# Rescheduling of the prologue's expert-weight splits on the Scalar and Vector engines

A Trainium2 kernel in raw Bass, reviewed for correctness before it was run.

## The reference

~~~python
import numpy as np
import jax
import jax.numpy as jnp
def _softmax(x, axis=-1):
    return jax.nn.softmax(x, axis=axis)
def _gelu(x):
    return jax.nn.gelu(x, approximate=True)
def _silu(x):
    return jax.nn.silu(x)
def _sigmoid(x):
    return jax.nn.sigmoid(x)
def _layernorm(x, axis=-1, eps=1e-05):
    m = jnp.mean(x, axis=axis, keepdims=True)
    v = jnp.var(x, axis=axis, keepdims=True)
    return (x - m) / jnp.sqrt(v + eps)
def _scatter_add(tgt, idx, src, axis=0):
    return tgt.at[idx].add(src)
def _segment_sum(src, seg, n):
    return jax.ops.segment_sum(src, seg, n)
kernel_name = 'mk_xattn_ffn_d1_seqx_r4_6feb5a'
def setup_inputs(seed: int=0):
    np.random.seed(seed)
    _w = jnp.asarray
    def _rec_inputs():
        import jax
        import jax.numpy as jnp
        _rk = jax.random.key(seed)
        x = -0.0003929 + 0.9999 * jax.random.normal(jax.random.fold_in(_rk, 1), (4, 1024, 256), jnp.float32)
        _lenS = 1024 - jax.random.randint(jax.random.fold_in(_rk, 7), (4,), 0, max(1, 1024 // 4) + 1, jnp.int32)
        _lenS2 = 154 - jax.random.randint(jax.random.fold_in(_rk, 8), (4,), 0, max(1, 154 // 4) + 1, jnp.int32)
        _ctx_1024P = jax.random.normal(jax.random.fold_in(_rk, 11), (4, 16, 256), jnp.float32)
        _ctx_1024c = jax.random.dirichlet(jax.random.fold_in(_rk, 511), 0.3 * jnp.ones((16,), jnp.float32), (4, 154))
        _ctx_1024t = jnp.einsum('bsk,bkd->bsd', _ctx_1024c, _ctx_1024P)
        _ctx_1024t = _ctx_1024t * jax.lax.rsqrt(jnp.mean(jnp.square(_ctx_1024t)) + 1e-12) * 0.953939
        ctx_1024 = 2.81802e-05 + 1.00001 * (_ctx_1024t + 0.3 * jax.random.normal(jax.random.fold_in(_rk, 611), (4, 154, 256), jnp.float32))
        _validS = jnp.arange(1024)[None, :] < _lenS[:, None]
        _validS2 = jnp.arange(154)[None, :] < _lenS2[:, None]
        _causal = jnp.tril(jnp.ones((1024, 1024), dtype=bool))
        mask_SxS2_bk0 = jnp.logical_not(jnp.broadcast_to(_validS2[0:1, :], (1024, 154)))
        return (x, ctx_1024, mask_SxS2_bk0)
    x, ctx_1024, mask_SxS2_bk0 = _rec_inputs()
    def _L0_xattn_setup():
        import jax, jax.numpy as jnp
        import numpy as np
        B, S, D = (8, 512, 256)
        key = jax.random.key(seed)
        ks = jax.random.split(key, 9)
        scale = 1.0 / np.sqrt(D)
        inp = {'query': jax.random.normal(ks[0], (B, S, D), dtype=jnp.float32), 'key': jax.random.normal(ks[1], (B, S, D), dtype=jnp.float32), 'value': jax.random.normal(ks[2], (B, S, D), dtype=jnp.float32), 'mask': jnp.tril(jnp.ones((S, S), dtype=bool)), 'Wq': jax.random.normal(ks[3], (D, D), dtype=jnp.float32) * scale, 'bq': jax.random.normal(ks[4], (D,), dtype=jnp.float32) * 0.02, 'Wk': jax.random.normal(ks[5], (D, D), dtype=jnp.float32) * scale, 'bk': jax.random.normal(ks[6], (D,), dtype=jnp.float32) * 0.02, 'Wv': jax.random.normal(ks[7], (D, D), dtype=jnp.float32) * scale, 'bv': jax.random.normal(ks[8], (D,), dtype=jnp.float32) * 0.02}
        return inp
    _L0_xattn_all = _L0_xattn_setup()
    _L0_xattn_in = {k: v for k, v in _L0_xattn_all.items() if k in ('Wq', 'bq', 'Wk', 'bk', 'Wv', 'bv')}
    del _L0_xattn_all
    def _L0_ffn_setup():
        import jax, jax.numpy as jnp
        import numpy as np
        B, L, D = (4, 256, 256)
        E, H, K = (16, 128, 8)
        EPS = 1e-12
        def _l2norm(v, axis=-1):
            n = jnp.sqrt(jnp.sum(v * v, axis=axis, keepdims=True))
            return v / jnp.maximum(n, EPS)
        if __name__ == '__main__':
            out = reference(**setup_inputs())
            print(out.shape)
        key = jax.random.key(seed)
        ks = jax.random.split(key, 8)
        s = lambda fan_in: 1.0 / np.sqrt(fan_in)
        return {'x': jax.random.normal(ks[0], (B, L, D), jnp.float32), 'gate_w': jax.random.normal(ks[1], (E, D), jnp.float32) * s(D), 'w_gate': jax.random.normal(ks[2], (E, D, H), jnp.float32) * s(D), 'w_up': jax.random.normal(ks[3], (E, D, H), jnp.float32) * s(D), 'w_down': jax.random.normal(ks[4], (E, H, D), jnp.float32) * s(H), 'sw_gate': jax.random.normal(ks[5], (D, H), jnp.float32) * s(D), 'sw_up': jax.random.normal(ks[6], (D, H), jnp.float32) * s(D), 'sw_down': jax.random.normal(ks[7], (H, D), jnp.float32) * s(H)}
    _L0_ffn_all = _L0_ffn_setup()
    _L0_ffn_in = {k: v for k, v in _L0_ffn_all.items() if k in ('gate_w', 'w_gate', 'w_up', 'w_down', 'sw_gate', 'sw_up', 'sw_down')}
    del _L0_ffn_all
    return {'x': x, 'ctx_1024': ctx_1024, 'mask_SxS2_bk0': mask_SxS2_bk0, 'L0_xattn_Wq': _L0_xattn_in['Wq'], 'L0_xattn_bq': _L0_xattn_in['bq'], 'L0_xattn_Wk': _L0_xattn_in['Wk'], 'L0_xattn_bk': _L0_xattn_in['bk'], 'L0_xattn_Wv': _L0_xattn_in['Wv'], 'L0_xattn_bv': _L0_xattn_in['bv'], 'L0_ffn_gate_w': _L0_ffn_in['gate_w'], 'L0_ffn_w_gate': _L0_ffn_in['w_gate'], 'L0_ffn_w_up': _L0_ffn_in['w_up'], 'L0_ffn_w_down': _L0_ffn_in['w_down'], 'L0_ffn_sw_gate': _L0_ffn_in['sw_gate'], 'L0_ffn_sw_up': _L0_ffn_in['sw_up'], 'L0_ffn_sw_down': _L0_ffn_in['sw_down']}
def reference(x, ctx_1024, mask_SxS2_bk0, L0_xattn_Wq, L0_xattn_bq, L0_xattn_Wk, L0_xattn_bk, L0_xattn_Wv, L0_xattn_bv, L0_ffn_gate_w, L0_ffn_w_gate, L0_ffn_w_up, L0_ffn_w_down, L0_ffn_sw_gate, L0_ffn_sw_up, L0_ffn_sw_down):
    import jax
    import jax.numpy as jnp
    def _L0_xattn_ref(query, key, value, mask, Wq, bq, Wk, bk, Wv, bv):
        import jax, jax.numpy as jnp
        import numpy as np
        B, S, D = (8, 512, 256)
        dk = Wq.shape[1]
        q = jnp.einsum('bsd,de->bse', query, Wq) + bq
        k = jnp.einsum('bsd,de->bse', key, Wk) + bk
        v = jnp.einsum('bsd,de->bse', value, Wv) + bv
        scores = jnp.einsum('bqd,bkd->bqk', q, k) / jnp.sqrt(jnp.asarray(dk, q.dtype))
        scores = jnp.where(mask, scores, jnp.asarray(-jnp.inf, scores.dtype))
        attn = jax.nn.softmax(scores, axis=-1)
        return jnp.einsum('bqk,bkd->bqd', attn, v)
    def _L0_ffn_ref(x, gate_w, w_gate, w_up, w_down, sw_gate, sw_up, sw_down):
        import jax, jax.numpy as jnp
        import numpy as np
        B, L, D = (4, 256, 256)
        E, H, K = (16, 128, 8)
        EPS = 1e-12
        def _l2norm(v, axis=-1):
            n = jnp.sqrt(jnp.sum(v * v, axis=axis, keepdims=True))
            return v / jnp.maximum(n, EPS)
        if __name__ == '__main__':
            out = reference(**setup_inputs())
            print(out.shape)
        b, l, d = x.shape
        xf = x.reshape(-1, d)
        logits = _l2norm(xf) @ _l2norm(gate_w).T
        scores = jax.nn.sigmoid(logits)
        topk_scores, topk_idx = jax.lax.top_k(scores, K)
        topk_w = topk_scores / jnp.sum(topk_scores, axis=-1, keepdims=True)
        combine = jnp.sum(jax.nn.one_hot(topk_idx, E, dtype=xf.dtype) * topk_w[..., None], axis=1)
        g = jnp.einsum('nd,edh->neh', xf, w_gate)
        u = jnp.einsum('nd,edh->neh', xf, w_up)
        y = jnp.einsum('neh,ehd->ned', jax.nn.silu(g) * u, w_down)
        routed = jnp.einsum('ned,ne->nd', y, combine)
        shared = jax.nn.silu(xf @ sw_gate) * (xf @ sw_up) @ sw_down
        return (routed + shared).reshape(b, l, d)
    x = x + _L0_xattn_ref(_layernorm(x, axis=-1), ctx_1024, ctx_1024, mask_SxS2_bk0, L0_xattn_Wq, L0_xattn_bq, L0_xattn_Wk, L0_xattn_bk, L0_xattn_Wv, L0_xattn_bv)
    x = x + _L0_ffn_ref(_layernorm(x, axis=-1), L0_ffn_gate_w, L0_ffn_w_gate, L0_ffn_w_up, L0_ffn_w_down, L0_ffn_sw_gate, L0_ffn_sw_up, L0_ffn_sw_down)
    return x
_drawn_inputs = setup_inputs
def setup_inputs(seed=0):
    import zlib
    import numpy as np
    out = dict(_drawn_inputs(seed))
    spreads = {}
    factors = {'L0_xattn_bq': 5.549, 'L0_xattn_bk': 8.0}
    for name, (base, spread) in spreads.items():
        noise = np.random.default_rng([zlib.crc32(name.encode()), seed]).standard_normal(out[name].shape)
        drawn = base * np.exp(spread * noise) if base else spread * noise
        out[name] = jnp.asarray(drawn.astype(out[name].dtype))
    for name, factor in factors.items():
        out[name] = (out[name] * factor).astype(out[name].dtype)
    return out
~~~

## The kernel before

This version passed the check below.

Parts that the change does not touch are left out, as marked.

~~~python
from contextlib import ExitStack
import concourse.bass as bass
from concourse import mybir
ALU = mybir.AluOpType
ACT = mybir.ActivationFunctionType
AX_X = mybir.AxisListType.X
F32 = mybir.dt.float32
F32R = mybir.dt.float32r
U32 = mybir.dt.uint32
U8 = mybir.dt.uint8
P = 128
LN_EPS = 1e-5
NORM_EPS = 1e-12
MASKED = -3e38
HI, LO = 0, 1
SPLIT_BY = {'A0': 1, 'A1': 2, 'exps': 3, 'probs': 6, 'V3': 6, 't2_hi': 8, 'tanh_scores': 10, 'tanh1': 12, 'hidden': 15, 'end': 17}
TURN_C0 = 0
WARM = 16
PE_AT = {'turn_x': (1.5, 1.5), 'scores': (3.5, 3.5), 'turn_p': (6.5, 6.5), 'attend': (8.5, 8.5), 'turn_ln2': (11.5, 11.5), 'logits': (13.5,), 'turn_z': (14.0,), 'turn_c': (15.5,)}
ACT_AT = {'t1_hi': (2.5, 2.5), 'exps': (4.5, 4.5), 'probs_hi': (7.5, 7.5), 't2_hi': (12.5, 12.5), 'read_z': (14.0,), 'tanh_scores': (14.5,), 'combine_rows': (16.5,)}
DVE_AT = {'ln1_stats': (0.5,), 'ln1_aggr': (0.5,), 'ln1_scale': (1.5, 1.5), 't1_lo': (2.5, 2.5), 'maxes': (4.5, 4.5), 'sum_reciprocal': (5.5,), 'probs_lo': (7.5, 7.5), 'residual': (9.5, 9.5), 'ln2_stats': (9.5,), 'ln2_aggr': (9.5,), 'ln2_scale': (10.5, 10.5), 't2_lo': (12.5, 12.5), 'sum_logits': (14.5,), 'top_eight': (15.5,), 'weights': (15.5,)}
POOL_AT = {'add_bias': (1.5,), 'ln1_std': (0.5,), 'ln2_std': (9.5,), 'inverse_norm': (10.5,)}
def xattn_moe_kernel(nc, x, ctx, mask, Wq, bq, Wk, bk, Wv, bv, gate_w, w_gate, w_up, w_down,
                     sw_gate, sw_up, sw_down, out):
    B, S, D = x.shape
    KEYS = ctx.shape[1]
    E, _, H = w_gate.shape
    TOK = 512
    TILES = TOK // P
    CHUNKS = B * S // TOK
    KD = D // P
    NE = E + 1
    TAIL = KEYS - P
    STACK = 96
    CKEYS = B * KEYS
    CT = -(-CKEYS // P)
    HALF = CKEYS // 2
    PAIRS = E // 2
    PLACES = 4
    WCOLS = 2 * KD * H + D
    UP0, DN0 = KD * H, 2 * KD * H
    SCALE = float(D) ** -0.5
    assert S == 2 * TOK and KD == 2 and H == P and 0 < TAIL <= 32 and E % 4 == 0 and NE % 2 == 1
    assert HALF <= 512 and CT * D + 2 * KD * CKEYS + D <= PLACES * 2 * TOK
    x_rows = x.rearrange("b s d -> (b s) d").rearrange("(c j p) d -> c p j d", p=P, j=TILES)
    c_rows = nc.dram_tensor("c_rows", [E, TOK], F32, kind="Internal").ap()
    out_rows = out.rearrange("b s d -> (b s) d").rearrange("(c j p) d -> c p j d", p=P, j=TILES)
    ctx_rows = ctx.rearrange("b s d -> (b s) d")
    with ExitStack() as stack:
        def sb(name, shape, dt=F32):
            return stack.enter_context(nc.sbuf_tensor(name, shape, dt))
        def sem(name):
            return stack.enter_context(nc.semaphore(name))
        W = sb("W", [P, NE, 2, WCOLS], F32R)
        A = sb("A", [P, B, KD, 2, KEYS], F32R)
        brow = sb("brow", [P, CKEYS])
        V = sb("V", [P, B, 2, D], F32R)
        Vtail = sb("Vtail", [STACK, B, D], F32R)
        G = sb("G", [P, KD, 2 * E], F32R)
        keep = sb("keep", [P, S // P, KEYS])
        ident = sb("ident", [P, P])
        minus_half = sb("minus_half", [P, TILES])
        xin = sb("xin", [P, TILES, D])
        x2 = sb("x2", [P, 2, TILES, D])
        xn = sb("xn", [P, TILES, D])
        xT = sb("xT", [P, 2, 2, KD, TOK], F32R)
        keepb = sb("keepb", [P, TILES, KEYS])
        att = sb("att", [P, TILES, KEYS])
        ptail = sb("ptail", [STACK, TOK], F32R)
        stats = sb("stats", [P, TILES, 6])
        meanvar = sb("meanvar", [P, TILES, 2])
        small = sb("small", [P, 12, TILES])
        var_eps, rstd, nmax, esum, rsum, rsq, nsq, inorm, ssum, srec = (small[:, i, :] for i in range(10))
        route = sb("route", [P, 4, TILES, E])
        z, score, rest, cw = (route[:, i] for i in range(4))
        top8 = sb("top8", [P, TILES, 8])
        cT = sb("cT", [P, TOK])
        cb = sb("cb", [P, PLACES, 2, TOK])
        hidden = sb("hidden", [P, 2, 2, TOK])
        ew = hidden[:, 0]
        h = hidden[:, 1]
        hs = sb("hs", [P, 2, 2, TOK], F32R)
        zT = sb("zT", [2 * E, TOK])
        STAGES = 3
        stage = sb("stage", [P, STAGES, WCOLS])
        cb_flat = cb[:].rearrange("p a b t -> p (a b t)")
        KD_KEYS = KD * CKEYS
        ctx_in = cb_flat[:, 0:CT * D].rearrange("p (t d) -> p t d", t=CT)
        wk_in = x2[:, 1, 0:KD, :]
        wq_in = x2[:, 0, 0:KD, :]
        wv_in = x2[:, 1, KD:2 * KD, :]
        ctxT = cb_flat[:, CT * D:CT * D + KD_KEYS].rearrange("p (k c) -> p k c", k=KD)
        wqT = hidden[:, 0, 0:KD, 0:D]
        KT = cb_flat[:, CT * D + KD_KEYS:CT * D + 2 * KD_KEYS].rearrange("p (k c) -> p k c", k=KD)
        bk_col = sb("bk_col", [P, KD])
        bq_col = sb("bq_col", [P, KD])
        bq_rep = hidden[:, 1, 0, 0:KD * P].rearrange("p (k m) -> p k m", k=KD)
        bv_row = hidden[0:1, 1, 1, 0:D]
        ones1 = sb("ones1", [1, P])
        gw_in = cb_flat[0:E, CT * D + 2 * KD_KEYS:CT * D + 2 * KD_KEYS + D]
        gw_n = zT[0:E, 0:D]
        gsq = sb("gsq", [E, 4])
        mask_in = cT[:].bitcast(U8)[:, 0:S // P * KEYS].rearrange("p (t k) -> p t k", k=KEYS)
        zero_keys = att[:, 0, :]
        def bank(name):
            return stack.enter_context(nc.psum_tensor(name, [P, 512], F32))
        gate_ps = [bank(f"gate_ps{i}") for i in range(2)]
        up_ps = [bank(f"up_ps{i}") for i in range(2)]
        y_ps = [bank(f"y_ps{i}") for i in range(2)]
        f_ps = [bank(f"f_ps{i}") for i in range(2)]
        v_ps = [up_ps, up_ps, gate_ps, gate_ps]
        (ctx_loaded, wk_loaded, wq_loaded, wv_loaded, bk_loaded, bq_loaded, gw_loaded, mask_loaded, x_loaded,
         stored, c_stored) = (
            sem(n) for n in ("ctx_loaded", "wk_loaded", "wq_loaded", "wv_loaded", "bk_loaded", "bq_loaded",
                             "gw_loaded", "mask_loaded", "x_loaded", "stored", "c_stored"))
        cb_loaded = [sem(f"cb_loaded{i}") for i in range(PLACES)]
        staged = [sem(f"staged{i}") for i in range(STAGES)]
        (consts_set, ctx_turned, ctxT_read, wq_turned, wqT_read, kt_made, kt_read, a_made, a_hi, a_lo, brow_made,
         brow_scaled, v_made, v_hi, v_lo, gate_summed, gate_inv, gate_scaled, gate_turned, gate_split,
         keep_set, pads_set, w_hi, w_lo) = (
            sem(n) for n in ("consts_set", "ctx_turned", "ctxT_read", "wq_turned", "wqT_read", "kt_made", "kt_read",
                             "a_made", "a_hi", "a_lo", "brow_made", "brow_scaled", "v_made", "v_hi", "v_lo",
                             "gate_summed", "gate_inv", "gate_scaled", "gate_turned", "gate_split", "keep_set",
                             "pads_set", "w_hi", "w_lo"))
        (ln1_stats, ln1_rstd, ln1_done, t1_turned, t1_hi, t1_lo, bias_added, scored, lo_added, maxes, maxed, exped, rsummed, p_turned, p_hi, p_lo,
         attended, x2_made, ln2_stats, ln2_rstd, inv_norms, ln2_done, t2_turned, t2_hi, t2_lo, routed_z, z_read, z_turned, z_summed,
         tanh_z, scores_set, topped, rest_set, picked, combined, c_turned, c_read, bn_step, pool_step) = (
            sem(n) for n in ("ln1_stats", "ln1_rstd", "ln1_done", "t1_turned", "t1_hi", "t1_lo", "bias_added", "scored", "lo_added", "maxes", "maxed",
                             "exped", "rsummed", "p_turned", "p_hi", "p_lo", "attended", "x2_made", "ln2_stats",
                             "ln2_rstd", "inv_norms", "ln2_done", "t2_turned", "t2_hi", "t2_lo", "routed_z", "z_read", "z_turned",
                             "z_summed", "tanh_z", "scores_set", "topped", "rest_set", "picked", "combined",
                             "c_turned", "c_read", "bn_step", "pool_step"))
        (gate_done, up_done, tanh_done, silu_done, prod_done, h_done, h_hi, h_lo, down_done, y_half, y_added) = (
            sem(n) for n in ("gate_done", "up_done", "tanh_done", "silu_done", "prod_done", "h_done",
                             "h_hi", "h_lo", "down_done", "y_half", "y_added"))
        FREE = 2
        def upto(b, hf, per, k):
            return b * (2 * per) + (per * hf + k)
        def first_chunk(b, hf):
            return isinstance(b, int) and b == 0 and hf == 0
        def wait_apart(eng, *waits):
            counts = [n if isinstance(n, int) else eng.to_reg(n) for _, n in waits]
            eng.wait_ge(consts_set, 1)
            for (what, _), n in zip(waits, counts):
                eng.wait_ge(what, n)
        def take(steps, table, at, b, hf):
            for name, step in steps.items():
                for part, place in enumerate(table[name]):
                    if place == at:
                        step(b, hf, part)
        def slot(hf, e):
            return (NE * hf + e) % 2
        def nxt(hf, e):
            return (hf, e) if e < NE else (hf + 1, e - NE)
        block = stack.enter_context(nc.Block())
        @block.sync
        def _(sp):
            sp.sem_inc(stored, 16 * FREE)
            sp.dma_start(ctx_in[:, 0:CT - 1, :], ctx_rows[0:(CT - 1) * P, :].rearrange("(t p) d -> p t d", p=P)) \
                .then_inc(ctx_loaded, 16)
            sp.dma_start(ctx_in[0:CKEYS - (CT - 1) * P, CT - 1, :], ctx_rows[(CT - 1) * P:CKEYS, :]) \
                .then_inc(ctx_loaded, 16)
            sp.dma_start(wk_in[:], Wk.rearrange("(k p) e -> p k e", p=P)).then_inc(wk_loaded, 16)
            sp.dma_start(wq_in, Wq.rearrange("(k p) e -> p k e", p=P)).then_inc(wq_loaded, 16)
            sp.dma_start(bk_col[:], bk.rearrange("(k p) -> p k", p=P), allow_slow_non_contiguous=True) \
                .then_inc(bk_loaded, 16)
            sp.dma_start(xin[:], x_rows[0]).then_inc(x_loaded, 16)
            sp.dma_start(wv_in, Wv.rearrange("(k p) e -> p k e", p=P)).then_inc(wv_loaded, 16)
            sp.dma_start(bv_row, bv.rearrange("(a d) -> a d", a=1)).then_inc(wv_loaded, 16)
            sp.dma_start(bq_col[:], bq.rearrange("(k p) -> p k", p=P), allow_slow_non_contiguous=True) \
                .then_inc(bq_loaded, 16)
            sp.dma_start(mask_in[:], mask.rearrange("(t p) k -> p t k", p=P)).then_inc(mask_loaded, 16)
            sp.dma_start(gw_in, gate_w).then_inc(gw_loaded, 16)
            for e in range(NE):
                if e >= STAGES:
                    sp.wait_ge(w_hi, e - STAGES + 1)
                    sp.wait_ge(w_lo, e - STAGES + 1)
                g, u, d = (sw_gate, sw_up, sw_down) if e == 0 else (w_gate[e - 1], w_up[e - 1], w_down[e - 1])
                s = stage[:, e % STAGES, :]
                sp.dma_start(s[:, 0:UP0].rearrange("p (k h) -> p k h", k=KD), g.rearrange("(k p) h -> p k h", p=P)) \
                    .then_inc(staged[e % STAGES], 16)
                sp.dma_start(s[:, UP0:DN0].rearrange("p (k h) -> p k h", k=KD), u.rearrange("(k p) h -> p k h", p=P)) \
                    .then_inc(staged[e % STAGES], 16)
                sp.dma_start(s[:, DN0:WCOLS], d).then_inc(staged[e % STAGES], 16)
            sp.wait_ge(x2_made, 2)
            sp.dma_start(xin[:], x_rows[1]).then_inc(x_loaded, 16)
            def spread(b, hf, pair):
                stored_c = (c_stored, upto(b, hf, 16, 16))
                if pair >= PLACES:
                    wait_apart(sp, (h_done, upto(b, hf, NE, 2 * (pair - PLACES) + 3 + FREE)))
                elif first_chunk(b, hf):
                    wait_apart(sp, stored_c)
                else:
                    wait_apart(sp, (h_done, upto(b, hf - 1, NE, 2 * (pair + PLACES) + 3 + FREE)), stored_c)
                sp.dma_start(cb[:, pair % PLACES].rearrange("p a t -> p (a t)"),
                             c_rows[2 * pair:2 * pair + 2, :].rearrange("a t -> (a t)").partition_broadcast(P)) \
                    .then_inc(cb_loaded[pair % PLACES], 16)
            for pair in range(PLACES):
                spread(0, 0, pair)
            def chunk(b, hf, load):
                for pair in range(PLACES, PAIRS):
                    spread(b, hf, pair)
                if load:
                    sp.wait_ge(x2_made, upto(b, hf, 2, 4))
                    sp.dma_start(xin[:], x_rows[b * 2 + (hf + 2)]).then_inc(x_loaded, 16)
                for pair in range(PLACES):
                    spread(b, hf + 1, pair)
                sp.wait_ge(y_added, upto(b, hf, 2, 2 + FREE))
                sp.dma_start(out_rows[b * 2 + hf], x2[:, hf]).then_inc(stored, 16)
            def last_stores():
                for q in range(2):
                    sp.wait_ge(y_added, 2 * CHUNKS + FREE - 1 + q)
                    sp.dma_start(out_rows[CHUNKS - 1, :, 2 * q:2 * q + 2, :], x2[:, 1, 2 * q:2 * q + 2, :]) \
                        .then_inc(stored, 16)
            with sp.Fori(0, B - 1) as b:
                chunk(b, 0, True)
# ... lines 217 to 223 left out
        def _(pe):
# ... lines 225 to 343 left out
            def logits(b, hf, _):
                pe.wait_ge(t2_hi, upto(b, hf, 2, 2))
                pe.wait_ge(t2_lo, upto(b, hf, 2, 2))
                par = hf % 2
# ... lines 348 to 363 left out
            def gate_up(b, hf, e):
                hf, e = nxt(hf, e)
                i, par = slot(hf, e), hf % 2
                if e == 0:
                    pe.wait_ge(t2_hi, upto(b, hf, 2, 2))
                    pe.wait_ge(t2_lo, upto(b, hf, 2, 2))
                if hf == 0:
# ... lines 371 to 394 left out
            def chunk(b, hf, front, last):
                for s in range(NE):
# ... lines 397 to 401 left out
                    if front:
                        take(steps, PE_AT, s + .5, b, hf + 1)
            steps = dict(turn_x=turn_x, scores=scores, turn_p=turn_p, attend=attend, turn_ln2=turn_ln2,
                         logits=logits, turn_z=turn_z, turn_c=turn_c)
            pe.sem_inc(down_done, FREE)
# ... lines 407 to 439 left out
        def _(act):
# ... lines 441 to 477 left out
            def split_upto(step):
                for e in range(len(split), SPLIT_BY[step]):
                    split.append(e)
                    split_w(e)
# ... lines 482 to 489 left out
            def t2_hi_(b, hf, k):
                turned_hi(t2_turned, t2_hi, b, hf, k)
            def exps(b, hf, q):
                act.wait_ge(maxed, upto(b, hf, 2, q + 1))
                for j in (2 * q, 2 * q + 1):
# ... lines 495 to 503 left out
            def read_z(b, hf, _):
                act.wait_ge(routed_z, upto(b, hf, 1, 1))
                af(zT[:], f_ps[0][0:2 * E, :], ACT.Copy).then_inc(z_read, 1)
            def tanh_scores(b, hf, _):
                act.wait_ge(z_summed, upto(b, hf, 1, 1))
                act.wait_ge(inv_norms, upto(b, hf, 1, 1))
# ... lines 510 to 534 left out
            def chunk(b, hf, front, last):
                for s in range(NE):
# ... lines 537 to 542 left out
                    if front:
                        take(steps, ACT_AT, s + .5, b, hf + 1)
            steps = dict(t1_hi=t1_hi_, exps=exps, probs_hi=probs_hi, t2_hi=t2_hi_, read_z=read_z, tanh_scores=tanh_scores,
                         combine_rows=combine_rows)
            act.sem_inc(h_hi, FREE)
# ... lines 548 to 550 left out
            t1_hi_(0, 0, 1)
            split_upto("A0")
            a_hi_(0)
            bias_row()
            split_upto("A1")
            a_hi_(1)
            act.wait_ge(pads_set, 2)
            v_hi_(0)
            router_norms()
            split_upto("exps")
            exps(0, 0, 0)
            v_hi_(1)
            exps(0, 0, 1)
            split_upto("probs")
            probs_hi(0, 0, 0)
            probs_hi(0, 0, 1)
            v_hi_(2)
            split_upto("V3")
            v_hi_(3)
            router_hi()
            split_upto("t2_hi")
            t2_hi_(0, 0, 0)
            t2_hi_(0, 0, 1)
            read_z(0, 0, 0)
            split_upto("tanh_scores")
            tanh_scores(0, 0, 0)
            tanh_gate(0, 0, 0)
            split_upto("tanh1")
            combine_rows(0, 0, 0)
            tanh_gate(0, 0, 1)
            split_upto("hidden")
            hidden_hi(0, 0, 0)
            split_upto("end")
            with act.Fori(0, B - 1) as b:
                chunk(b, 0, True, False)
# ... lines 586 to 589 left out
        def _(dve):
            V_ = nc.vector
# ... lines 592 to 636 left out
            def split_upto(step):
                for e in range(len(split), SPLIT_BY[step]):
                    split.append(e)
                    split_w(e)
# ... lines 641 to 675 left out
            def t2_lo_(b, hf, k):
                turned_lo(t2_hi, t2_lo, b, hf, k)
            def mask_and_max(b, hf, q):
                if q == 0:
# ... lines 680 to 769 left out
            def chunk(b, hf, front, last):
# ... lines 771 to 779 left out
                add_y(b, hf)
            steps = dict(ln1_stats=ln1_stats_, ln1_aggr=ln1_aggr, ln1_scale=ln1_scale, t1_lo=t1_lo_,
                         maxes=mask_and_max, sum_reciprocal=sum_reciprocal, probs_lo=probs_lo, residual=residual,
                         ln2_stats=ln2_stats_, ln2_aggr=ln2_aggr, ln2_scale=ln2_scale, t2_lo=t2_lo_,
# ... lines 784 to 796 left out
            keep_mask()
            split_upto("A0")
            a_lo_(0)
            split_upto("A1")
            a_lo_(1)
            v_lo_(0)
            split_upto("exps")
            mask_and_max(0, 0, 0)
            v_lo_(1)
            mask_and_max(0, 0, 1)
            sum_reciprocal(0, 0, 0)
            router_scaled()
            split_upto("probs")
            dve.wait_ge(pads_set, 2)
            probs_lo(0, 0, 0)
# ... lines 812 to 816 left out
            ln2_aggr(0, 0, 0)
            split_upto("V3")
            v_lo_(3)
            router_lo()
            ln2_scale(0, 0, 0)
            ln2_scale(0, 0, 1)
            split_upto("t2_hi")
            t2_lo_(0, 0, 0)
            t2_lo_(0, 0, 1)
            split_upto("tanh_scores")
            sum_logits(0, 0, 0)
            top_eight(0, 0, 0)
            weights(0, 0, 0)
            silu_up(0, 0, 0)
            split_upto("tanh1")
            silu_up(0, 0, 1)
            split_upto("hidden")
            hidden_lo(0, 0, 0)
            split_upto("end")
            with dve.Fori(0, B - 1) as b:
                chunk(b, 0, True, False)
# ... lines 838 to 841 left out
        def _(pool):
# ... lines 843 to 911 left out
            std_step, norm_step = sem("std_step"), sem("norm_step")
            steps = dict(add_bias=add_bias, ln1_std=ln1_std, ln2_std=ln2_std, inverse_norm=inverse_norm)
            pool.sem_inc(h_done, FREE)
            setup()
# ... lines 916 to 927 left out
_INS = ['x', 'ctx_1024', 'mask_SxS2_bk0', 'L0_xattn_Wq', 'L0_xattn_bq', 'L0_xattn_Wk', 'L0_xattn_bk',
        'L0_xattn_Wv', 'L0_xattn_bv', 'L0_ffn_gate_w', 'L0_ffn_w_gate', 'L0_ffn_w_up', 'L0_ffn_w_down',
        'L0_ffn_sw_gate', 'L0_ffn_sw_up', 'L0_ffn_sw_down']
def kernel(**inputs):
# ... lines 932 to 936 left out
    for name in _INS:
        a = _np.ascontiguousarray(inputs[name])
        arrays[f"in_{name}_dram"] = a
        args.append(nc.dram_tensor(f"in_{name}_dram", a.shape, mybir.dt.from_np(a.dtype), kind="ExternalInput").ap())
    out = nc.dram_tensor("out_0_dram", arrays["in_x_dram"].shape, F32, kind="ExternalOutput").ap()
# ... lines 942 to 945 left out
~~~

## The change

Each expert's weights arrive in a three-slot stage buffer and are split into a high and a low float32r half by ScalarE and VectorE. The table `SPLIT_BY` states how many experts must be split by each named point of the prologue. The new table keeps the attention and routing front of the first chunk free of splits, so that this latency-bound chain runs unhindered. Three experts are split around the first gate activations, and the remaining fourteen just before the main loop.

~~~diff
--- before.py
+++ after.py
@@ -12,9 +12,9 @@
 LN_EPS = 1e-5
 NORM_EPS = 1e-12
 MASKED = -3e38
 HI, LO = 0, 1
-SPLIT_BY = {'A0': 1, 'A1': 2, 'exps': 3, 'probs': 6, 'V3': 6, 't2_hi': 8, 'tanh_scores': 10, 'tanh1': 12, 'hidden': 15, 'end': 17}
+SPLIT_BY = dict(A0=0, A1=0, exps=0, probs=0, V3=0, t2_hi=0, tanh_scores=0, tanh1=3, hidden=3, end=17)
 TURN_C0 = 0
 WARM = 16
 PE_AT = {'turn_x': (1.5, 1.5), 'scores': (3.5, 3.5), 'turn_p': (6.5, 6.5), 'attend': (8.5, 8.5), 'turn_ln2': (11.5, 11.5), 'logits': (13.5,), 'turn_z': (14.0,), 'turn_c': (15.5,)}
 ACT_AT = {'t1_hi': (2.5, 2.5), 'exps': (4.5, 4.5), 'probs_hi': (7.5, 7.5), 't2_hi': (12.5, 12.5), 'read_z': (14.0,), 'tanh_scores': (14.5,), 'combine_rows': (16.5,)}
~~~

## The check

The check is the build for the chip, then a run in the instruction-level simulator with its race detector on. The run must end, and the outputs must be finite and agree with the reference within bounds. The ways it can end:

A. it passes
B. a data race: two accesses to the same memory (SBUF, PSUM or DRAM) that nothing orders, a PSUM bank conflict among them
C. a semaphore race: a wait that different increments can meet, or an increment or clear that is not ordered with a wait and can change what the wait sees
D. deadlock or hang: instructions wait on each other for ever, whether the build finds the cycle, the simulator stops, or the run times out
E. NaN or inf turns up in an output or on the way
F. wrong values: finite, but they differ from the reference by more than the check allows
G. a read of memory that was never written or still holds another tile's data, or an access out of bounds
H. the build refuses the kernel: no space, an operand or instruction that the hardware rules do not allow, or a check of the builder such as low-precision accumulation
I. the chip stops the program with an error

## The review, before the run

Only `SPLIT_BY` changes. No buffer, shape, dtype or formula moves. The total is still 17 per engine, because `end=17` and `range(len(split), SPLIT_BY[step])` continues from the list's length. An empty range for a zero entry is legal. What changes is the place of each split in two in-order instruction streams, so the main risk is a wait cycle.

**Stage loads (SP).** Experts 0, 1 and 2 load without a wait, since `if e >= STAGES` guards it. Expert 3 then needs `w_hi >= 1` and `w_lo >= 1`, and expert 16 needs 14 of each. Everything the front reads (context, Wk, Wq, Wv, biases, mask, gate_w, first x tile) is issued before this loop. A parked SP therefore does not starve the front. The slot reuse guard is unchanged.

**ScalarE, in program order.** Steps `A0` to `tanh_scores` now split nothing. The stream then reads:
- `tanh_scores(0, 0, 0)`
- `tanh_gate(0, 0, 0)`
- `split_upto("tanh1")`, which makes splits 0, 1 and 2
- `combine_rows(0, 0, 0)`, then `tanh_gate(0, 0, 1)`

`tanh_gate(0, 0, 0)` reads expert 0's gate product in PSUM, so it must wait for the first `gate_done`. PE makes that product in `gate_up` for expert 0 from `W[:, 0]`. The body under `if hf == 0:` is left out. The first chunk is when the weights become available, so the wait on `w_hi` and `w_lo` likely sits there; without one, the old version would have raced unless PE's other waits already covered the splits. At this point `w_hi` is 0, and the first increment stands behind the blocked `tanh_gate`.

The cycle is: ACT waits for `gate_done`, PE waits for expert 0's split, and that split is later in ACT's own stream. The Trainium skill's PSUM page calls the ScalarE and VectorE queues strict FIFO, so nothing can pull the split forward. In the old table `tanh_scores: 10` had split ten experts before this line.

**VectorE.** The same inversion appears: `silu_up(0, 0, 0)` comes before `split_upto("tanh1")`. It needs the expert's tanh and up product, while `w_lo` is still 0. Even a repaired ACT order would leave PE without the low half of expert 0.

**SP again.** It stays at expert 3's `w_hi >= 1`, so it never issues the second x tile or a `spread`. It is a victim and no separate cause.

**Would the later entries be safe?** `tanh1=3` covers expert 1 before `tanh_gate(0, 0, 1)` and `silu_up(0, 0, 1)`. With `hidden=3`, `spread` cannot start, since SP needs 14 splits first. The only hidden step in the prologue is for expert 0. That is the shared expert, and the `h_done` counts in `spread` (pair 0 released at 3) place it outside every pair. `end=17` then lets SP finish. So the entries that break are the zeros before `tanh_gate(0, 0, 0)`; at least 1 is needed at `tanh_scores` on both engines.

**Other failures.** Removing early splits could remove an incidental ordering, for example VectorE learning of ScalarE's progress through `w_hi`. The aliases `hidden`, `cb` and `x2` appear to have semaphores of their own (`ctxT_read`, `wqT_read`, `kt_read`), so a race reported earlier is unlikely. A read of unwritten `W` would need PE to have no weight wait. Numerics do not change, the build sees the same operands, and SBUF and PSUM allocation are the same.

The least trusted place is `tanh_gate(0, 0, 0)` ahead of `split_upto("tanh1")` on ACT, with its mirror in `silu_up` on DVE.

A 3%, B 2%, C 1%, D 91%, E 0.5%, F 0.5%, G 1%, H 0.5%, I 0.5%

Forecast: D.

## The result

The version deadlocked.

~~~text
DeadlockException: Deadlock detected!
simulate(): machine quiescent with 6 timeline(s) still parked — deadlock:
  core 0 I-3000: parked on SemWait { wait: SyncWait { sync_type: semaphore, id: 181, ant_name: Some("gate_done"), wait_mode: sem_ge_imm, wait_value: Some(1), wait_reg: None }, receive_overhead_ns: 4 }
  core 0 I-3816: parked on SemWait { wait: SyncWait { sync_type: semaphore, id: 183, ant_name: Some("tanh_done"), wait_mode: sem_ge_imm, wait_value: Some(1), wait_reg: None }, receive_overhead_ns: 7 }
  core 0 I-3818: parked on DeviceAcquire { device: Engine { engine: DVE, component: WAIT_STAGE }, role: OTHER, parts: DeviceParts { mask: 65535, mode: 0 } }
  core 0 I-4813: parked on SemWait { wait: SyncWait { sync_type: semaphore, id: 185, ant_name: Some("prod_done"), wait_mode: sem_ge_imm, wait_value: Some(3), wait_reg: None }, receive_overhead_ns: 8 }
  core 0 I-526: parked on SemWait { wait: SyncWait { sync_type: semaphore, id: 140, ant_name: Some("w_hi"), wait_mode: sem_ge_imm, wait_value: Some(1), wait_reg: None }, receive_overhead_ns: 12 }
  core 0 I-74: parked on SemWait { wait: SyncWait { sync_type: semaphore, id: 140, ant_name: Some("w_hi"), wait_mode: sem_ge_imm, wait_value: Some(1), wait_reg: None }, receive_overhead_ns: 0 }
  Core 0: ACT waits for PE, PE waits for ACT.
  The program has branches, so an instruction said to be still to come may never run.
  Core 0: ACT is stuck at I-3000 (EventSemaphore, just before kernel.py:528): gate_done (Sem181) is 0 and must be >= 1. PE I-532 (Matmult, kernel.py:230) would add 1, but comes 6 instructions after I-526, where PE is stuck; 67 more instructions would add to it.
  Core 0: PE is stuck at I-526 (EventSemaphore, just before kernel.py:228): w_hi (Sem140) is 0 and must be >= 1. ACT I-3003 (Activation, kernel.py:484) would add 1, but comes 2 instructions after I-3000, where ACT is stuck; 16 more instructions would add to it.
  Core 0: PL is stuck at I-4813 (EventSemaphore, just before kernel.py:897): prod_done (Sem185) is 2 and must be >= 3. DVE I-3819 (TensorTensor, kernel.py:755) would add 1, but comes 2 instructions after I-3816, where DVE is stuck; 67 more instructions would add to it.
  Core 0: SP is stuck at I-74 (EventSemaphore, just before kernel.py:180): w_hi (Sem140) is 0 and must be >= 1. ACT I-3003 (Activation, kernel.py:484) would add 1, but comes 2 instructions after I-3000, where ACT is stuck; 16 more instructions would add to it.
[cut]
~~~

## The repair

A later version passed the same check. Against the failing version:

~~~diff
--- before.py
+++ after.py
@@ -7,19 +7,19 @@
 F32 = mybir.dt.float32
 F32R = mybir.dt.float32r
 U32 = mybir.dt.uint32
 U8 = mybir.dt.uint8
 P = 128
 LN_EPS = 1e-5
 NORM_EPS = 1e-12
 MASKED = -3e38
 HI, LO = 0, 1
-SPLIT_BY = dict(A0=0, A1=0, exps=0, probs=0, V3=0, t2_hi=0, tanh_scores=0, tanh1=3, hidden=3, end=17)
+SPLIT_BY = dict(A0=0, A1=0, exps=0, probs=0, V3=0, t2_hi=0, tanh_scores=2, tanh1=3, hidden=3, end=17)
 TURN_C0 = 0
 WARM = 16
 PE_AT = {'turn_x': (1.5, 1.5), 'scores': (3.5, 3.5), 'turn_p': (6.5, 6.5), 'attend': (8.5, 8.5), 'turn_ln2': (11.5, 11.5), 'logits': (13.5,), 'turn_z': (14.0,), 'turn_c': (15.5,)}
 ACT_AT = {'t1_hi': (2.5, 2.5), 'exps': (4.5, 4.5), 'probs_hi': (7.5, 7.5), 't2_hi': (12.5, 12.5), 'read_z': (14.0,), 'tanh_scores': (14.5,), 'combine_rows': (16.5,)}
 DVE_AT = {'ln1_stats': (0.5,), 'ln1_aggr': (0.5,), 'ln1_scale': (1.5, 1.5), 't1_lo': (2.5, 2.5), 'maxes': (4.5, 4.5), 'sum_reciprocal': (5.5,), 'probs_lo': (7.5, 7.5), 'residual': (9.5, 9.5), 'ln2_stats': (9.5,), 'ln2_aggr': (9.5,), 'ln2_scale': (10.5, 10.5), 't2_lo': (12.5, 12.5), 'sum_logits': (14.5,), 'top_eight': (15.5,), 'weights': (15.5,)}
 POOL_AT = {'add_bias': (1.5,), 'ln1_std': (0.5,), 'ln2_std': (9.5,), 'inverse_norm': (10.5,)}
 def xattn_moe_kernel(nc, x, ctx, mask, Wq, bq, Wk, bk, Wv, bv, gate_w, w_gate, w_up, w_down,
                      sw_gate, sw_up, sw_down, out):
     B, S, D = x.shape
~~~

## Why

`SPLIT_BY` places the weight splits within the program order of ScalarE and VectorE. Both engines run the prologue in the order in which the code writes it.

Take ScalarE in the failing version. Every entry up to `tanh_scores` is 0, so none of the early `split_upto` calls emits anything. The stream then reads, in code order:

1. `tanh_scores(0, 0, 0)`
2. `tanh_gate(0, 0, 0)`, headed by a wait for `gate_done` >= 1
3. `split_upto("tanh1")`, the first call that emits splits and so the first to increment `w_hi`

On PE the wait for `w_hi` >= 1 comes first, and the matmul that raises `gate_done` comes 6 instructions later.

With these places fixed, the cycle follows. ACT is parked at step 2 and needs PE's matmul. PE is parked ahead of that matmul and needs `w_hi`. The increment of `w_hi` is behind ACT's own parked wait.

The message agrees in each place:
- ACT is at I-3000, "gate_done (Sem181) is 0 and must be >= 1".
- PE is at I-526, "w_hi (Sem140) is 0 and must be >= 1". I-532 would raise `gate_done`.
- ACT's I-3003 would raise `w_hi`, "but comes 2 instructions after I-3000". The "16 more instructions" make 17 in all, one per expert (`NE = E + 1`, with 16 routed experts).

The tool states it as "ACT waits for PE, PE waits for ACT."

The other engines are held up behind this pair:
- SP waits for `w_hi` >= 1. In `sp.wait_ge(w_hi, e - STAGES + 1)` that is e = 3, the first load that reuses a stage slot.
- DVE waits for `tanh_done` >= 1. `silu_up(0, 0, 0)` stands before DVE's first emitted splits, in its own `split_upto("tanh1")`.
- Pool waits for `prod_done` >= 3. The next increment is a DVE instruction behind DVE's parked wait.

The repair changes one entry, `tanh_scores=0` to `tanh_scores=2`. ACT's `split_upto("tanh_scores")` stands before `tanh_scores(0, 0, 0)` and `tanh_gate(0, 0, 0)`. It now splits experts 0 and 1 there, and both are already loadable, since SP issues the first three experts without a wait. `w_hi` can reach 2 before ACT waits for `gate_done`.

DVE reads the same table. Its own call stands before `sum_logits(0, 0, 0)` and `silu_up(0, 0, 0)`, so the low halves of those two experts also move ahead of DVE's wait. The inversion is gone on both engines, and the repaired version passed the whole check. This is a cure: no wait was dropped or weakened.

The zeros for `A0` to `t2_hi`, and the entries `tanh1=3`, `hidden=3` and `end=17`, stayed in the passing version. They are not at fault with `tanh_scores=2`.

Not settled:
- Whether `tanh_scores=1` would do. By the printed order expert 0 must be split before `tanh_gate(0, 0, 0)`; PE's lines, which would show whether more is needed, are left out, and this was not run.
- Whether PE also waits for `w_lo` at that place. The message shows only its wait for `w_hi`, and a repair of ScalarE alone was not run.
- Why `prod_done` already holds 2. No printed line shows it.

## On a chip

The kernel would hang on a chip too, since ScalarE takes its own stream in order and nothing could pull the split ahead of the parked wait. This rests on the code order and on the Trainium skill's page "Debugging Trainium Hangs", which lists an unsatisfiable set of semaphore waits among the causes of hangs; no chip run is shown.

## The review in hindsight

The review named the fault and the letter. The deciding step was to write out ScalarE's stream with the zero entries taken as empty, and to see `tanh_gate(0, 0, 0)` ahead of `split_upto("tanh1")`. From there "ACT waits for `gate_done`, PE waits for expert 0's split, and that split is later in ACT's own stream" matches the tool's I-3000, I-526 and I-3003.

PE's wait for the weights was not printed. The review inferred it, as likely, from the earlier version having passed the race detector: "without one, the old version would have raced" unless PE's other waits already covered the splits. The run confirmed the wait for `w_hi`. The matching wait for `w_lo` remains an inference.

Calling SP "a victim and no separate cause", parked at `w_hi >= 1`, was exact. For VectorE it saw `silu_up(0, 0, 0)` ahead of the splits, and the run shows DVE parked on `tanh_done`. Its advice that "at least 1 is needed at `tanh_scores` on both engines" points at the entry the repair changed, which became 2. Whether 1 would suffice was not run.

## What to carry to other kernels

When a table or schedule moves work within an in-order engine stream, list the first consumer of that work on every other engine, and check that the moved work still comes before any wait which that consumer must satisfy, directly or through another engine. An unchanged total says nothing here: all 17 splits were still in the program, but the first stood behind a wait that needed it. Work deferred from a latency-bound front still has a latest legal place, and that place must be found on each engine that reads the table.
